# Re-spacing the layer-1 weight splits over the first two units, with the constant loads and the input-normalisation shift moved in the engine streams

A Trainium2 kernel in raw Bass, reviewed for correctness before it was run.

## The reference

~~~python
import numpy as np
import jax
import jax.numpy as jnp
def _softmax(x, axis=-1):
    return jax.nn.softmax(x, axis=axis)
def _gelu(x):
    return jax.nn.gelu(x, approximate=True)
def _silu(x):
    return jax.nn.silu(x)
def _sigmoid(x):
    return jax.nn.sigmoid(x)
def _layernorm(x, axis=-1, eps=1e-5):
    m = jnp.mean(x, axis=axis, keepdims=True)
    v = jnp.var(x, axis=axis, keepdims=True)
    return (x - m) / jnp.sqrt(v + eps)
def _scatter_add(tgt, idx, src, axis=0):
    return tgt.at[idx].add(src)
def _segment_sum(src, seg, n):
    return jax.ops.segment_sum(src, seg, n)
kernel_name = 'mk_adj_preln_d1_adj_768_d8fa71'
def setup_inputs(seed: int = 0):
    np.random.seed(seed)
    _w = jnp.asarray
    def _rec_inputs():
        import jax
        import jax.numpy as jnp
        _gk = jax.random.key(seed)
        x = -0.0004039 + 1 * jax.random.normal(jax.random.fold_in(_gk, 1), (128, 64, 768), jnp.float32)
        _w = (1.0 + jnp.arange(64, dtype=jnp.float32)) ** -0.5
        _w = _w / _w.mean()
        _pij = jnp.clip(0.125 * _w[:, None] * _w[None, :], 0.0, 1.0)
        _a = jax.random.uniform(jax.random.fold_in(_gk, 2), (128, 64, 64)) < _pij
        _af = _a.astype(jnp.float32)
        adj = _af
        return x, adj
    x, adj = _rec_inputs()
    def _L0_gnn_setup():
        import jax, jax.numpy as jnp
        import numpy as np
        B, S, H, L = (32, 512, 768, 2)
        def _layer_norm(z, a, b, eps=0.001):
            mu = jnp.mean(z, axis=-1, keepdims=True)
            sigma = jnp.std(z, axis=-1, keepdims=True, ddof=1)
            return (z - mu) / (sigma + eps) * a + b
        key = jax.random.key(seed)
        ks = jax.random.split(key, 6)
        hidden_state = jax.random.normal(ks[0], (B, S, H), dtype=jnp.float32)
        adjacency_matrix = (jax.random.uniform(ks[1], (B, S, S)) < 0.2).astype(jnp.float32)
        W_left = 0.05 * jax.random.normal(ks[2], (L, H, H), dtype=jnp.float32)
        W_right = 0.05 * jax.random.normal(ks[3], (L, H, H), dtype=jnp.float32)
        W_lin = 0.05 * jax.random.normal(ks[4], (L, H, H), dtype=jnp.float32)
        b_lin = jnp.zeros((L, H), dtype=jnp.float32)
        ln_a = jnp.ones((L, H), dtype=jnp.float32)
        ln_b = jnp.zeros((L, H), dtype=jnp.float32)
        return {'hidden_state': hidden_state, 'adjacency_matrix': adjacency_matrix, 'W_left': W_left, 'W_right': W_right, 'W_lin': W_lin, 'b_lin': b_lin, 'ln_a': ln_a, 'ln_b': ln_b}
    _L0_gnn_all = _L0_gnn_setup()
    _L0_gnn_in = {k: v for k, v in _L0_gnn_all.items() if k in ('W_left', 'W_right', 'W_lin', 'b_lin', 'ln_a', 'ln_b', )}
    del _L0_gnn_all
    return {
        "x": x,
        "adj": adj,
        "L0_gnn_W_left": _L0_gnn_in["W_left"],
        "L0_gnn_W_right": _L0_gnn_in["W_right"],
        "L0_gnn_W_lin": _L0_gnn_in["W_lin"],
        "L0_gnn_b_lin": _L0_gnn_in["b_lin"],
        "L0_gnn_ln_a": _L0_gnn_in["ln_a"],
        "L0_gnn_ln_b": _L0_gnn_in["ln_b"],
    }
def reference(x, adj, L0_gnn_W_left, L0_gnn_W_right, L0_gnn_W_lin, L0_gnn_b_lin, L0_gnn_ln_a, L0_gnn_ln_b):
    import jax
    import jax.numpy as jnp
    def _L0_gnn_ref(hidden_state, adjacency_matrix, W_left, W_right, W_lin, b_lin, ln_a, ln_b):
        import jax, jax.numpy as jnp
        import numpy as np
        B, S, H, L = (32, 512, 768, 2)
        def _layer_norm(z, a, b, eps=0.001):
            mu = jnp.mean(z, axis=-1, keepdims=True)
            sigma = jnp.std(z, axis=-1, keepdims=True, ddof=1)
            return (z - mu) / (sigma + eps) * a + b
        temper = float(np.sqrt(H))
        adj = adjacency_matrix
        adj_tri = jnp.triu(adj, k=1)
        diag_mask = jnp.triu(adj, k=0) - adj_tri
        h = hidden_state
        for l in range(L):
            m_left = jnp.einsum('bsh,oh->bso', h, W_left[l])
            m_right = jnp.einsum('bsh,oh->bso', h, W_right[l])
            u_left = jnp.einsum('bih,bjh->bij', h, m_left) / temper
            u_right = jnp.einsum('bih,bjh->bij', h, m_right) / temper
            u = u_left * adj_tri + u_left * diag_mask + u_right * jnp.swapaxes(adj_tri, 1, 2)
            delta_exp_u = jnp.exp(u) * adj
            attention = delta_exp_u / (jnp.sum(delta_exp_u, axis=2, keepdims=True) + 1e-10)
            h_lin = jnp.einsum('bsh,oh->bso', h, W_lin[l]) + b_lin[l]
            ctx = jnp.matmul(attention, h_lin)
            h = jax.nn.relu(_layer_norm(ctx, ln_a[l], ln_b[l]))
        return h
    h = jnp.maximum(_layernorm(x, axis=-1), 0.0)
    x = x + _L0_gnn_ref(h, adj, L0_gnn_W_left, L0_gnn_W_right, L0_gnn_W_lin, L0_gnn_b_lin, L0_gnn_ln_a, L0_gnn_ln_b)
    return x
_drawn_inputs = setup_inputs
def setup_inputs(seed=0):
    import zlib
    import numpy as np
    out = dict(_drawn_inputs(seed))
    spreads = {'L0_gnn_b_lin': (0.0, 0.1), 'L0_gnn_ln_a': (1.0, 0.2), 'L0_gnn_ln_b': (0.0, 0.1)}
    factors = {}
    for name, (base, spread) in spreads.items():
        noise = np.random.default_rng([zlib.crc32(name.encode()), seed]).standard_normal(out[name].shape)
        drawn = base * np.exp(spread * noise) if base else spread * noise
        out[name] = jnp.asarray(drawn.astype(out[name].dtype))
    for name, factor in factors.items():
        out[name] = (out[name] * factor).astype(out[name].dtype)
    return out
~~~

## The kernel before

This version passed the check below.

~~~python
from contextlib import ExitStack
import concourse.bass as bass
from concourse import mybir
P = 128
F32 = mybir.dt.float32
F16 = mybir.dt.float16
ALU = mybir.AluOpType
ACT = mybir.ActivationFunctionType
W_SCALE = 2.0 ** 6
ATT_SCALE = 2.0 ** 11
LN_X_EPS = 1e-5
LN_EPS = 1e-3
DEN_EPS = 1e-10
def wait(eng, sem, count):
    if isinstance(count, int) and count <= 0:
        return
    eng.wait_ge(sem, count)
def build(nc, x, adj, adjt, wt, b_lin, ln_a, ln_b, out):
    GRAPHS, S, _ = adj.shape
    H = x.shape[1]
    K = H // P
    HALF = H // 2
    PAIRS = 4
    ROWS = PAIRS * P
    GG = 2 * PAIRS
    NGROUP = GRAPHS // GG
    ITER = NGROUP // 2
    TEMPER_INV = 1.0 / float(H) ** 0.5
    STD_FIX = (H / (H - 1.0)) ** 0.5
    MB = 2 * K
    VH = 2 * PAIRS
    X_STEP = 6
    WCH = 6 * K
    WSLOT = 4
    with ExitStack() as ctx:
        def sb(name, shape, dt=F32):
            return ctx.enter_context(nc.sbuf_tensor(name, shape, dt))
        def sem(name):
            return ctx.enter_context(nc.semaphore(name))
        w_hi = [sb(f"w_hi{m}", [P, K, H], F16) for m in range(6)]
        w_lo = [sb(f"w_lo{m}", [P, K, H], F16) for m in range(6)]
        ht_hi = [sb(f"ht_hi{i}", [P, K, ROWS], F16) for i in range(2)]
        ht_lo = [sb(f"ht_lo{i}", [P, K, ROWS], F16) for i in range(2)]
        mt_hi = [sb(f"mt_hi{i}", [P, GG, 2, S], F16) for i in range(2)]
        mt_lo = [sb(f"mt_lo{i}", [P, GG, 2, S], F16) for i in range(2)]
        v_hi = sb("v_hi", [P, PAIRS, H], F16)
        v_lo = sb("v_lo", [P, PAIRS, H], F16)
        att_hi = sb("att_hi", [P, PAIRS, P], F16)
        att_lo = sb("att_lo", [P, PAIRS, P], F16)
        norm_rows = [sb(f"norm_rows{i}", [P, H]) for i in range(2)]
        res_rows = [sb(f"res_rows{i}", [P, H]) for i in range(2)]
        x_in = [sb(f"x_in{i}", [P, H]) for i in range(2)]
        h_hi = [sb(f"h_hi{i}", [P, H], F16) for i in range(2)]
        h_lo = [sb(f"h_lo{i}", [P, H], F16) for i in range(2)]
        b_lin_bc = [sb(f"b_lin_bc{l}", [P, H]) for l in range(2)]
        a_bc = [sb(f"a_bc{l}", [P, H]) for l in range(2)]
        b_bc = [sb(f"b_bc{l}", [P, H]) for l in range(2)]
        v_sum = [sb(f"v_sum{i}", [P, HALF]) for i in range(2)]
        mask = sb("mask", [P, GG, S])
        adj_e = sb("adj_e", [P, PAIRS, S])
        um = sb("um", [P, GG, S])
        u_shift = sb("u_shift", [P, PAIRS, S])
        den = u_shift
        e_t = sb("e_t", [P, PAIRS, S])
        tri = sb("tri", [P, S])
        block_ones = sb("block_ones", [P, P])
        half_pow = sb("half_pow", [P, 1])
        neg_half_pow = sb("neg_half_pow", [P, 1])
        x_bn = sb("x_bn", [P, PAIRS, 2, 6])
        x_mv = sb("x_mv", [P, PAIRS, 2])
        x_var = sb("x_var", [P, PAIRS])
        x_scale = sb("x_scale", [P, PAIRS])
        x_bias = sb("x_bias", [P, PAIRS])
        c_bn = sb("c_bn", [P, PAIRS, 2, 6])
        c_mv = sb("c_mv", [P, PAIRS, 2])
        c_sd = sb("c_sd", [P, PAIRS])
        c_den = sb("c_den", [P, PAIRS])
        c_scale = sb("c_scale", [P, PAIRS])
        carrier = sb("carrier", [P, 1])
        c_bias = sb("c_bias", [P, PAIRS])
        first_h = [(h_hi[i][:], h_lo[i][:]) for i in range(2)]
        for t in x_in:
            halves = t[:].bitcast(F16)
            first_h.append((halves[:, 0:H], halves[:, H:2 * H]))
        w_stage = [t[:] for t in (res_rows[0], res_rows[1], norm_rows[0], norm_rows[1])]
        for t in (v_hi, v_lo):
            halves = t[:].rearrange("p a h -> p (a h)").bitcast(F32)
            w_stage += [halves[:, 0:H], halves[:, H:2 * H]]
        w_stage += [x_in[0][:], x_in[1][:]]
        x_stage = []
        for t in (ht_hi[1], ht_lo[1]):
            halves = t[:].rearrange("p a h -> p (a h)").bitcast(F32)
            x_stage += [halves[:, 0:H], halves[:, H:2 * H]]
        ps_w = [ctx.enter_context(nc.psum_tensor(f"ps_w{i}", [P, 512], F32)) for i in range(4)]
        ps_s = ctx.enter_context(nc.psum_tensor("ps_s", [P, GG, S], F32))
        ps_s_flat = ps_s[:].rearrange("p g r -> p (g r)")
        ps_x = ctx.enter_context(nc.psum_tensor("ps_x", [P, 512], F32))
        ps_c = [ctx.enter_context(nc.psum_tensor(f"ps_c{i}", [P, 512], F32)) for i in range(2)]
        s_const = sem("const_in")
        s_w = [sem(f"w_in{i}") for i in range(len(w_stage))]
        s_w_first = [sem(f"w_first_in{i}") for i in range(WSLOT)]
        s_x0_in = [sem(f"x_stage_in{i}") for i in range(PAIRS)]
        s_x_in = [sem(f"x_rows_in{i}") for i in range(2)]
        s_res_in = [sem(f"res_rows_in{i}") for i in range(2)]
        s_out = [sem(f"out_stored{i}") for i in range(2)]
        s_adj_in = sem("adj_in")
        s_adje_in = sem("adj_e_in")
        s_setup = sem("pool_setup")
        s_clear = sem("att_cleared")
        s_w_hi = sem("w_hi_done")
        s_w_lo = sem("w_lo_done")
        s_x_bn = sem("x_bn_done")
        s_x_mv = sem("x_mv_done")
        s_x_var = sem("x_var_done")
        s_x_scale = sem("x_scale_done")
        s_x_bias = sem("x_bias_done")
        s_x_norm = sem("x_norm_done")
        s_m = sem("m_done")
        s_m_hi = sem("m_hi_done")
        s_m_lo = sem("m_lo_done")
        s_s = sem("scores_done")
        s_mask = sem("mask_done")
        s_um = sem("um_done")
        s_shift = sem("u_shift_done")
        s_u = sem("u_done")
        s_exp = sem("exp_done")
        s_e = sem("e_done")
        s_den = sem("den_done")
        s_den_rd = sem("den_read")
        s_recip = sem("recip_done")
        s_att = sem("att_done")
        s_att_hi = sem("att_hi_done")
        s_att_lo = sem("att_lo_done")
        s_v = sem("v_done")
        s_v_sum = sem("v_sum_done")
        s_v_hi = sem("v_hi_done")
        s_v_lo = sem("v_lo_done")
        s_av = sem("av_done")
        s_c_bn = sem("c_bn_done")
        s_c_mv = sem("c_mv_done")
        s_c_sd = sem("c_sd_done")
        s_c_den = sem("c_den_done")
        s_c_scale = sem("c_scale_done")
        s_c_bias = sem("c_bias_done")
        s_norm = sem("norm_done")
        s_na = sem("norm_times_a_done")
        s_nb = sem("norm_plus_b_done")
        s_h_hi = sem("h_hi_done")
        s_h_lo = sem("h_lo_done")
        s_final = sem("final_done")
        s_ht = [sem(f"ht_in{i}") for i in range(2)]
        s_ht_first = [sem(f"ht_first_in{p}") for p in range(PAIRS)]
        s_carrier = sem("sync_carrier")
        def all_units(eng, unit):
            unit(0, 0)
            unit(1, 0)
            with eng.Fori(0, ITER - 1) as i:
                unit(2, i)
                unit(3, i)
                unit(0, i + 1)
                unit(1, i + 1)
            unit(2, ITER - 1)
            unit(3, ITER - 1)
        def has_context(pos, it):
            return not (pos == 0 and isinstance(it, int) and it == 0)
        def transposes(pos):
            return pos in (1, 2)
        def finals(pos, it):
            return pos in (0, 3) and has_context(pos, it)
        def is_last(pos, it):
            return pos == 3 and isinstance(it, int) and it == ITER - 1
        def last_banks(p):
            return (ps_c[0], ps_c[1]) if p % 2 == 0 else (ps_s_flat, ps_x)
        def final_group(pos, it):
            return 2 * it if pos == 3 else 2 * it - 1
        def prepares(pos, it):
            return pos == 0 or (pos == 3 and not (isinstance(it, int) and it == ITER - 1))
        def prepared_group(pos, it):
            return 2 * it + 1 if pos == 0 else 2 * it + 2
        LAYER1_STEPS = [(0, 2 + i) for i in range(10)] + [(1, 8 + i) for i in range(8)]
        SECOND = 3 * K + [n for n, _ in LAYER1_STEPS].index(1)
        def chunks_at(pos, it, step):
            if not (isinstance(it, int) and it == 0):
                return []
            return [3 * K + i for i, at in enumerate(LAYER1_STEPS) if at == (pos, step)]
        w_slot = [c % (2 * WSLOT) if c < 4 * WSLOT else c % WSLOT if c < SECOND else (0, 1, 8, 9)[(c - SECOND) % 4]
                  for c in range(WCH)]
        w_before = [max([b for b in range(c) if w_slot[b] == w_slot[c]], default=-1) for c in range(WCH)]
        w_turn = [1 if c < WSLOT else w_slot[WSLOT:c + 1].count(w_slot[c]) for c in range(WCH)]
        w_in = s_w_first + [s_w[w_slot[c]] for c in range(WSLOT, WCH)]
        def load_weights(eng, c):
            if w_slot[c] >= 2 * WSLOT and w_before[c] < 0:
                eng.wait_ge(s_h_lo, 2 * PAIRS)
            wait(eng, s_w_lo, w_before[c] + 1)
            m, k = c // K, c % K
            eng.dma_start(w_stage[w_slot[c]], wt[m, k * P:(k + 1) * P, :]).then_inc(w_in[c], 16)
        FIRST_ORDER = [(0, 0), (1, 0)]
        for o in range(K - 2):
            FIRST_ORDER += [(o, 1), (o + 2, 0)]
        FIRST_ORDER += [(K - 2, 1), (K - 1, 1)]
        def m_block(first, j):
            if not first:
                return j // 2, j % 2, ps_w[j % 4], j + 1
            o, side = FIRST_ORDER[j]
            return o, side, (ps_w + ps_c)[o] if side == 0 else ps_w[o % 2], K * side + o + 1
        def m_read(first, o, side):
            return FIRST_ORDER.index((o, side)) + 1 if first else 2 * o + side + 1
        block = ctx.enter_context(nc.Block())
        @block.sync
        def _(sp):
            def load_x(g, n, q):
                if isinstance(n, int) and n == 0 and q < 2:
                    sp.wait_ge(s_ht_first[q + 2], 32)
                else:
                    sp.wait_ge(s_h_lo, PAIRS * (n + 1) + max(q - 1, 0))
                sp.dma_start(x_in[q % 2][:], x[bass.ds(g * ROWS + q * P, P), :]).then_inc(s_x_in[q % 2], 16)
            def load_res(G, p):
                wait(sp, s_out[p % 2], 32 * G + 16 * (p // 2))
                sp.dma_start(res_rows[p % 2][:], x[bass.ds(G * ROWS + p * P, P), :]).then_inc(s_res_in[p % 2], 16)
            def store(G, p):
                wait(sp, s_final, PAIRS * G + p + 1)
                sp.dma_start(out[bass.ds(G * ROWS + p * P, P), :], res_rows[p % 2][:]).then_inc(s_out[p % 2], 16)
            def transpose(pos, it, p):
                n = 4 * it + pos
                sp.wait_ge(s_h_lo, PAIRS * (n + 1) + p + 1)
                sp.sem_inc(s_carrier, 1)
                if p == 0 and has_context(pos, it):
                    sp.wait_ge(s_v, VH * n)
                    sp.sem_inc(s_carrier, 1)
                for src, dst in ((h_hi, ht_hi), (h_lo, ht_lo)):
                    sp.dma_start_transpose(dst[(pos + 1) % 2][:, :, p * P:(p + 1) * P], src[p % 2][:]
                                           ).then_inc(s_ht[p % 2], 16)
            def load_adj(pos, it):
                n = 4 * it + pos
                g = 2 * it + pos % 2
                wait(sp, s_um, n)
                sp.dma_start(mask[0:S, :, :], adjt[bass.ds(g * GG, GG), :, :].rearrange("g j i -> j g i")
                             ).then_inc(s_adj_in, 16)
                sp.dma_start(mask[S:P, :, :], adj[bass.ds(g * GG, GG), :, :].rearrange("g j i -> j g i")
                             ).then_inc(s_adj_in, 16)
                wait(sp, s_e, 2 * n)
                of_pair = adjt[bass.ds(g * GG, GG), :, :].rearrange("(p s) j i -> s j p i", s=2)
                for s in range(2):
                    sp.dma_start(adj_e[s * S:(s + 1) * S, :, :], of_pair[s]).then_inc(s_adje_in, 16)
            def unit(pos, it):
                load_adj(pos, it)
                fin, pre = finals(pos, it), prepares(pos, it)
                G, g = final_group(pos, it), prepared_group(pos, it)
                n = 4 * it + pos
                if transposes(pos):
                    for p in range(PAIRS):
                        transpose(pos, it, p)
                if pos == 3:
                    wait(sp, s_w_lo, WCH)
                if pre:
                    load_x(g, n, 0)
                    load_x(g, n, 1)
                if fin:
                    load_res(G, 0)
                    load_res(G, 1)
                    store(G, 0)
                    load_res(G, 2)
                    store(G, 1)
                    load_res(G, 3)
                    store(G, 2)
                if pre:
                    transpose(pos, it, 0)
                    load_x(g, n, 2)
                if fin:
                    store(G, 3)
                if pre:
                    transpose(pos, it, 1)
                    load_x(g, n, 3)
                    transpose(pos, it, 2)
                    transpose(pos, it, 3)
            for q in range(PAIRS):
                sp.dma_start(x_stage[q], x[q * P:(q + 1) * P, :]).then_inc(s_x0_in[q], 16)
                if q == 1:
                    for c in range(2):
                        load_weights(sp, c)
            for p in range(PAIRS):
                sp.wait_ge(s_h_hi, p + 1)
                sp.dma_start_transpose(ht_hi[0][:, :, p * P:(p + 1) * P], first_h[p][0]).then_inc(s_ht_first[p], 16)
                if p == 0:
                    for c in range(2, WSLOT):
                        load_weights(sp, c)
                sp.wait_ge(s_h_lo, p + 1)
                sp.dma_start_transpose(ht_lo[0][:, :, p * P:(p + 1) * P], first_h[p][1]).then_inc(s_ht_first[p], 16)
            for l in range(2):
                sp.dma_start(b_lin_bc[l][:], b_lin[l:l + 1, :].broadcast_to([P, H])).then_inc(s_const, 16)
                sp.dma_start(a_bc[l][:], ln_a[l:l + 1, :].broadcast_to([P, H])).then_inc(s_const, 16)
                sp.dma_start(b_bc[l][:], ln_b[l:l + 1, :].broadcast_to([P, H])).then_inc(s_const, 16)
            all_units(sp, unit)
            G = NGROUP - 1
            load_res(G, 0)
            load_res(G, 1)
            for p in range(PAIRS):
                store(G, p)
                if p + 2 < PAIRS:
                    load_res(G, p + 2)
            for i in range(2):
                wait(sp, s_out[i], 32 * NGROUP)
        @block.gpsimd
        def _(pool):
            steps = [0]
            def finish(ins):
                steps[0] += 1
                ins.then_inc(s_setup, 1)
                pool.wait_ge(s_setup, steps[0])
            finish(nc.gpsimd.memset(half_pow[:], 0.5))
            finish(nc.gpsimd.memset(neg_half_pow[:], -0.5))
            finish(nc.gpsimd.memset(tri[:], 1.0))
            finish(nc.gpsimd.affine_select(out=tri[0:S, :], in_=tri[0:S, :], compare_op=ALU.is_ge, fill=0.0,
                                           base=0, pattern=[[-1, S]], channel_multiplier=1))
            finish(nc.gpsimd.affine_select(out=tri[S:P, :], in_=tri[S:P, :], compare_op=ALU.is_gt, fill=0.0,
                                           base=0, pattern=[[1, S]], channel_multiplier=-1))
            finish(nc.gpsimd.memset(block_ones[:], 0.0))
            finish(nc.gpsimd.memset(block_ones[0:S, 0:S], 1.0))
            finish(nc.gpsimd.memset(block_ones[S:P, S:P], 1.0))
            def x_stats(g, q):
                pool.wait_ge(s_x_var, PAIRS * g + q + 1)
                nc.gpsimd.tensor_tensor(x_scale[:, q:q + 1], x_var[:, q:q + 1], neg_half_pow[:], ALU.pow
                                        ).then_inc(s_x_scale, 1)
            def context_stats(c, p):
                pool.wait_ge(s_c_mv, c + 1)
                nc.gpsimd.tensor_tensor(c_sd[:, p:p + 1], c_mv[:, p, 1:2], half_pow[:], ALU.pow).then_inc(s_c_sd, 1)
            def unit(pos, it):
                n = 4 * it + pos
                pool.wait_ge(s_adj_in, 32 * n + 32)
                nc.gpsimd.tensor_tensor(mask[:], mask[:], tri[:].unsqueeze(1).broadcast_to([P, GG, S]),
                                        ALU.mult).then_inc(s_mask, 1)
                if not has_context(pos, it):
                    q = 0
                    for c in range(3 * K, SECOND + WSLOT):
                        while q < PAIRS and (w_slot[c] >= 2 * WSLOT or
                                             (0, X_STEP + 2 * q) <= LAYER1_STEPS[max(c - WSLOT - 3 * K, 0)]):
                            x_stats(prepared_group(pos, it), q)
                            q += 1
                        load_weights(pool, c)
                    assert q == PAIRS
                    return
                for p in range(PAIRS):
                    context_stats(4 * (n - 1) + p, p)
                if prepares(pos, it):
                    for q in range(PAIRS):
                        x_stats(prepared_group(pos, it), q)
                if isinstance(it, int) and n == 1:
                    for c in range(SECOND + WSLOT, WCH):
                        load_weights(pool, c)
            for q in range(PAIRS):
                x_stats(0, q)
                if q >= 2:
                    load_weights(pool, WSLOT + q - 2)
            for c in range(WSLOT + 2, 3 * K):
                load_weights(pool, c)
            all_units(pool, unit)
            for p in range(PAIRS):
                context_stats(4 * (4 * ITER - 1) + p, p)
        @block.scalar
        def _(act):
            def split_weights(c):
                m, k = c // K, c % K
                act.wait_ge(w_in[c], 16 * w_turn[c])
                nc.scalar.activation(w_hi[m][:, k, :], w_stage[w_slot[c]], ACT.Copy, scale=W_SCALE
                                     ).then_inc(s_w_hi, 1)
            def h_hi_part(rows, u, p):
                act.wait_ge(s_ht[p % 2], 32 * (2 * (u - 1) + p // 2))
                nc.scalar.activation(h_hi[p % 2][:], rows, ACT.Relu).then_inc(s_h_hi, 1)
            def x_norm(g, u, q):
                first = isinstance(g, int) and g == 0
                rows, high = (x_stage[q], first_h[q][0]) if first else (x_in[q % 2][:], h_hi[q % 2][:])
                scale, bias = x_scale[:, q:q + 1], x_bias[:, q:q + 1]
                if not first:
                    wait(act, s_ht[q % 2], 32 * (2 * (u - 1) + q // 2))
                act.wait_ge(s_x_bias, PAIRS * g + q + 1)
                nc.scalar.activation(high, rows, ACT.Relu, scale=scale, bias=bias).then_inc(s_h_hi, 1)
                act.wait_ge(s_h_hi, PAIRS * u + q + 1)
                nc.scalar.activation(rows, rows, ACT.Relu, scale=scale, bias=bias).then_inc(s_x_norm, 1)
            def norm(c, p, slot_wait, banks=ps_c):
                if p >= 2:
                    act.wait_ge(*slot_wait)
                act.wait_ge(s_c_bias, c + 1)
                for i in range(2):
                    ins = nc.scalar.activation(norm_rows[p % 2][:, i * HALF:(i + 1) * HALF], banks[i][:, 0:HALF],
                                               ACT.Identity, scale=c_scale[:, p:p + 1], bias=c_bias[:, p:p + 1])
                ins.then_inc(s_norm, 1)
            def last_norm(p):
                norm(4 * (4 * ITER - 1) + p, p, (s_final, PAIRS * (NGROUP - 1) + p - 1), last_banks(p))
            def prepare(pos, it, step):
                q = (step - X_STEP) // 2
                if prepares(pos, it) and 0 <= q < PAIRS and (step - X_STEP) % 2 == 1:
                    x_norm(prepared_group(pos, it), 4 * it + pos + 1, q)
            def unit(pos, it):
                n = 4 * it + pos
                first = isinstance(it, int) and n == 0
                for j in range(MB):
                    o, side, bank, ended = m_block(first, j)
                    act.wait_ge(s_m, MB * n + ended)
                    if side == 0:
                        wait(act, s_s, K * n + o - 1)
                    nc.scalar.activation(mt_hi[o % 2][:, :, side, :],
                                         bank[:].rearrange("f (g r) -> f g r", r=S), ACT.Copy,
                                         scale=1.0 / W_SCALE).then_inc(s_m_hi, 1)
                    if transposes(pos) and j in (3, 5, 7, 9):
                        p = (j - 3) // 2
                        act.wait_ge(s_nb, 4 * (n - 1) + p + 1)
                        h_hi_part(norm_rows[p % 2][:], n + 1, p)
                    if has_context(pos, it) and j in (2, 4, 6, 8):
                        if isinstance(it, int) and n == 1:
                            act.wait_ge(s_w_lo, SECOND)
                        p = j // 2 - 1
                        norm(4 * (n - 1) + p, p,
                             (s_final, PAIRS * final_group(pos, it) + p - 1) if finals(pos, it) else
                             (s_h_lo, PAIRS * (n + 1) + p - 1))
                    prepare(pos, it, j)
                    for c in chunks_at(pos, it, j):
                        split_weights(c)
                for h in range(VH):
                    act.wait_ge(s_v_sum, VH * n + h + 1)
                    if h == 0:
                        wait(act, s_av, 4 * n)
                    nc.scalar.activation(v_hi[:, h // 2, (h % 2) * HALF:(h % 2 + 1) * HALF], v_sum[h % 2][:],
                                         ACT.Copy).then_inc(s_v_hi, 1)
                    if h == 0:
                        act.wait_ge(s_um, n + 1)
                        nc.scalar.copy(u_shift[0:S, :, :], um[S:P, 0::2, :]).then_inc(s_shift, 1)
                        nc.scalar.copy(u_shift[S:P, :, :], um[0:S, 1::2, :]).then_inc(s_shift, 1)
                        act.wait_ge(s_u, 2 * n + 2)
                        nc.scalar.activation(e_t[:], u_shift[:], ACT.Exp, scale=TEMPER_INV).then_inc(s_exp, 1)
                    prepare(pos, it, MB + h)
                    for c in chunks_at(pos, it, MB + h):
                        split_weights(c)
                    if is_last(pos, it) and h == VH - 1:
                        last_norm(0)
            x_norm(0, 0, 0)
            x_norm(0, 0, 1)
            split_weights(0)
            split_weights(1)
            x_norm(0, 0, 2)
            split_weights(2)
            x_norm(0, 0, 3)
            split_weights(3)
            for c in range(4, 3 * K):
                split_weights(c)
            act.wait_ge(s_const, 6 * 16)
            all_units(act, unit)
            for p in range(1, PAIRS):
                last_norm(p)
        @block.vector
        def _(dve):
            def carry_wait():
                nc.vector.memset(carrier[:], 0.0)
            def split_weights(c):
                m, k = c // K, c % K
                dve.wait_ge(s_w_hi, c + 1)
                nc.vector.scalar_tensor_tensor(w_lo[m][:, k, :], w_stage[w_slot[c]], W_SCALE, w_hi[m][:, k, :],
                                               ALU.mult, ALU.subtract).then_inc(s_w_lo, 1)
            def x_row_stats(g, q):
                if isinstance(g, int) and g == 0:
                    rows = x_stage[q]
                    dve.wait_ge(s_x0_in[q], 16)
                else:
                    rows = x_in[q % 2][:]
                    dve.wait_ge(s_x_in[q % 2], 32 * g + 16 * (q // 2) - 16)
                for i in range(2):
                    nc.vector.bn_stats(x_bn[:, q, i, :], rows[:, i * HALF:(i + 1) * HALF]).then_inc(s_x_bn, 1)
                dve.wait_ge(s_x_bn, 8 * g + 2 * q + 2)
                carry_wait()
                nc.vector.bn_aggr(x_mv[:, q, :], x_bn[:, q, :, :].rearrange("p a b -> p (a b)")).then_inc(s_x_mv, 1)
                dve.wait_ge(s_x_mv, PAIRS * g + q + 1)
                nc.vector.tensor_scalar(x_var[:, q:q + 1], x_mv[:, q, 1:2], LN_X_EPS, None, ALU.add
                                        ).then_inc(s_x_var, 1)
            def x_shift(g, q):
                dve.wait_ge(s_x_scale, PAIRS * g + q + 1)
                nc.vector.scalar_tensor_tensor(x_bias[:, q:q + 1], x_mv[:, q, 0:1], -1.0, x_scale[:, q:q + 1],
                                               ALU.mult, ALU.mult).then_inc(s_x_bias, 1)
            def h_lo_part(u, p):
                dve.wait_ge(s_h_hi, PAIRS * u + p + 1)
                nc.vector.scalar_tensor_tensor(h_lo[p % 2][:], norm_rows[p % 2][:], 0.0, h_hi[p % 2][:],
                                               ALU.max, ALU.subtract).then_inc(s_h_lo, 1)
            def x_lo(g, q):
                rows, (high, low) = ((x_stage[q], first_h[q]) if isinstance(g, int) and g == 0 else
                                     (x_in[q % 2][:], (h_hi[q % 2][:], h_lo[q % 2][:])))
                dve.wait_ge(s_x_norm, PAIRS * g + q + 1)
                nc.vector.tensor_tensor(low, rows, high, ALU.subtract).then_inc(s_h_lo, 1)
            def context_stats(c, p, banks=ps_c):
                dve.wait_ge(s_av, c + 1)
                for i in range(2):
                    nc.vector.bn_stats(c_bn[:, p, i, :], banks[i][:, 0:HALF]).then_inc(s_c_bn, 1)
                dve.wait_ge(s_c_bn, 2 * c + 2)
                carry_wait()
                nc.vector.bn_aggr(c_mv[:, p, :], c_bn[:, p, :, :].rearrange("p a b -> p (a b)")).then_inc(s_c_mv, 1)
            def context_scale(c, p):
                dve.wait_ge(s_c_sd, c + 1)
                nc.vector.tensor_scalar(c_den[:, p:p + 1], c_sd[:, p:p + 1], STD_FIX, LN_EPS * ATT_SCALE,
                                        ALU.mult, ALU.add).then_inc(s_c_den, 1)
                dve.wait_ge(s_c_den, c + 1)
                nc.vector.reciprocal(c_scale[:, p:p + 1], c_den[:, p:p + 1]).then_inc(s_c_scale, 1)
                dve.wait_ge(s_c_scale, c + 1)
                nc.vector.scalar_tensor_tensor(c_bias[:, p:p + 1], c_mv[:, p, 0:1], -1.0, c_scale[:, p:p + 1],
                                               ALU.mult, ALU.mult).then_inc(s_c_bias, 1)
            def affine(c, p, layer):
                rows = norm_rows[p % 2]
                dve.wait_ge(s_norm, c + 1)
                nc.vector.tensor_tensor(rows[:], rows[:], a_bc[layer][:], ALU.mult).then_inc(s_na, 1)
                dve.wait_ge(s_na, c + 1)
                nc.vector.tensor_tensor(rows[:], rows[:], b_bc[layer][:], ALU.add).then_inc(s_nb, 1)
            def final(c, G, p):
                affine(c, p, 1)
                res = res_rows[p % 2]
                dve.wait_ge(s_nb, c + 1)
                dve.wait_ge(s_res_in[p % 2], 32 * G + 16 * (p // 2) + 16)
                nc.vector.scalar_tensor_tensor(res[:], norm_rows[p % 2][:], 0.0, res[:], ALU.max, ALU.add
                                               ).then_inc(s_final, 1)
            def v_lo_part(n, h):
                dve.wait_ge(s_v_hi, VH * n + h + 1)
                at = slice((h % 2) * HALF, (h % 2 + 1) * HALF)
                nc.vector.tensor_tensor(v_lo[:, h // 2, at], v_sum[h % 2][:], v_hi[:, h // 2, at], ALU.subtract
                                        ).then_inc(s_v_lo, 1)
            LAST = 4 * (4 * ITER - 1)
            def last_stats(p):
                context_stats(LAST + p, p, last_banks(p))
                context_scale(LAST + p, p)
            def prepare(pos, it, step):
                q, odd = divmod(step - X_STEP, 2)
                if prepares(pos, it):
                    if 1 <= q <= PAIRS and not odd:
                        x_lo(prepared_group(pos, it), q - 1)
                    if 0 <= q < PAIRS:
                        (x_shift if odd else x_row_stats)(prepared_group(pos, it), q)
            def unit(pos, it):
                n = 4 * it + pos
                layer = pos // 2
                first = isinstance(it, int) and n == 0
                for j in range(MB):
                    o, side, bank, _ = m_block(first, j)
                    dve.wait_ge(s_m_hi, MB * n + j + 1)
                    nc.vector.scalar_tensor_tensor(mt_lo[o % 2][:, :, side, :],
                                                   bank[:].rearrange("f (g r) -> f g r", r=S),
                                                   1.0 / W_SCALE,
                                                   mt_hi[o % 2][:, :, side, :], ALU.mult, ALU.subtract
                                                   ).then_inc(s_m_lo, 1)
                    if has_context(pos, it) and j in (2, 4, 6, 8):
                        context_scale(4 * (n - 1) + j // 2 - 1, j // 2 - 1)
                    if has_context(pos, it) and j in (1, 3, 5, 7):
                        context_stats(4 * (n - 1) + j // 2, j // 2)
                    if transposes(pos) and j in (3, 5, 7, 9):
                        affine(4 * (n - 1) + (j - 3) // 2, (j - 3) // 2, 0)
                    if transposes(pos) and j in (4, 6, 8, 10):
                        p = (j - 4) // 2
                        h_lo_part(n + 1, p)
                    if finals(pos, it) and j in (3, 5, 7, 9):
                        p = (j - 3) // 2
                        final(4 * (n - 1) + p, final_group(pos, it), p)
                    prepare(pos, it, j)
                    for c in chunks_at(pos, it, j - 1):
                        split_weights(c)
                for h in range(VH):
                    if h >= 1:
                        v_lo_part(n, h - 1)
                    dve.wait_ge(s_v, VH * n + h + 1)
                    nc.vector.scalar_tensor_tensor(v_sum[h % 2][:], ps_w[h % 4][:, 0:HALF], 1.0 / W_SCALE,
                                                   b_lin_bc[layer][:, (h % 2) * HALF:(h % 2 + 1) * HALF],
                                                   ALU.mult, ALU.add).then_inc(s_v_sum, 1)
                    if h == 0:
                        dve.wait_ge(s_s, K * n + K)
                        dve.wait_ge(s_mask, n + 1)
                        nc.vector.tensor_tensor(um[:], ps_s[:], mask[:], ALU.mult).then_inc(s_um, 1)
                        for s in range(2):
                            at = slice(s * S, (s + 1) * S)
                            dve.wait_ge(s_shift, 2 * n + 1 + s)
                            nc.vector.tensor_tensor(u_shift[at, :, :], um[at, s::2, :], u_shift[at, :, :], ALU.add
                                                    ).then_inc(s_u, 1)
                    if h == 1:
                        dve.wait_ge(s_exp, n + 1)
                        dve.wait_ge(s_adje_in, 32 * n + 32)
                        nc.vector.tensor_tensor(e_t[:], e_t[:], adj_e[:], ALU.mult).then_inc(s_e, 2)
                    if h == 4:
                        dve.wait_ge(s_den, n + 1)
                        nc.vector.tensor_scalar(den[:], ps_x[:, 0:PAIRS * S].rearrange("p (a b) -> p a b", b=S),
                                                DEN_EPS, None, ALU.add).then_inc(s_den_rd, 1)
                        dve.wait_ge(s_den_rd, n + 1)
                        nc.vector.reciprocal(den[:], den[:]).then_inc(s_recip, 1)
                        dve.wait_ge(s_recip, n + 1)
                        nc.vector.scalar_tensor_tensor(e_t[:], e_t[:], ATT_SCALE, den[:], ALU.mult, ALU.mult
                                                       ).then_inc(s_att, 1)
                        dve.wait_ge(s_att, n + 1)
                        for s in range(2):
                            at = slice(s * S, (s + 1) * S)
                            nc.vector.tensor_copy(att_hi[at, :, at], e_t[at, :, :]).then_inc(s_att_hi, 1)
                        for s in range(2):
                            at = slice(s * S, (s + 1) * S)
                            dve.wait_ge(s_att_hi, 2 * n + 1 + s)
                            nc.vector.tensor_tensor(att_lo[at, :, at], e_t[at, :, :], att_hi[at, :, at],
                                                    ALU.subtract).then_inc(s_att_lo, 1)
                    prepare(pos, it, MB + h)
                    for c in chunks_at(pos, it, MB + h - 1):
                        split_weights(c)
                    if is_last(pos, it) and h == VH - 1:
                        last_stats(0)
                v_lo_part(n, VH - 1)
            nc.vector.memset(att_hi[:], 0.0).then_inc(s_clear, 1)
            nc.vector.memset(att_lo[:], 0.0).then_inc(s_clear, 1)
            dve.wait_ge(s_clear, 2)
            x_row_stats(0, 0)
            x_row_stats(0, 1)
            x_shift(0, 0)
            x_shift(0, 1)
            x_lo(0, 0)
            x_row_stats(0, 2)
            x_lo(0, 1)
            x_shift(0, 2)
            split_weights(0)
            x_row_stats(0, 3)
            x_shift(0, 3)
            split_weights(1)
            x_lo(0, 2)
            split_weights(2)
            x_lo(0, 3)
            split_weights(3)
            for c in range(4, 3 * K):
                split_weights(c)
            dve.wait_ge(s_const, 6 * 16)
            all_units(dve, unit)
            for p in range(1, PAIRS):
                last_stats(p)
                final(LAST + p - 1, NGROUP - 1, p - 1)
            final(LAST + PAIRS - 1, NGROUP - 1, PAIRS - 1)
        @block.tensor
        def _(pe):
            def three_passes(ps, pieces, sem, weights_moving=False):
                last = len(pieces) - 1
                for i, (st_hi, st_lo, mv_hi, mv_lo) in enumerate(pieces):
                    nc.tensor.matmul(ps, st_hi, mv_hi, start=(i == 0), stop=False)
                    nc.tensor.matmul(ps, st_hi, mv_lo, start=False, stop=False)
                    ins = nc.tensor.matmul(ps, st_lo, mv_hi, start=False, stop=(i == last))
                if sem is not None:
                    ins.then_inc(sem, 1)
            def scores(n, buf, o, first):
                pe.wait_ge(s_m_lo, MB * n + m_read(first, o, 1))
                if o == 0:
                    wait(pe, s_um, n)
                for q in range(GG):
                    at = slice(q * S, (q + 1) * S)
                    m_hi = mt_hi[o % 2][:, q, :, :].rearrange("f s r -> f (s r)")
                    m_lo = mt_lo[o % 2][:, q, :, :].rearrange("f s r -> f (s r)")
                    for i, (m, h) in enumerate(((m_hi, ht_hi), (m_hi, ht_lo), (m_lo, ht_hi))):
                        ins = nc.tensor.matmul(ps_s[:, q, :], m, h[buf][:, o, at],
                                               start=(o == 0 and q == 0 and i == 0), stop=(o == K - 1 and i == 2),
                                               skip_group_check=True)
                ins.then_inc(s_s, 1)
            def context_of(p, banks):
                for i in range(2):
                    at = slice(i * HALF, (i + 1) * HALF)
                    three_passes(banks[i][:, 0:HALF],
                                 [(att_hi[:, p, :], att_lo[:, p, :], v_hi[:, p, at], v_lo[:, p, at])],
                                 s_av if i == 1 else None)
            def context(c, p, n):
                if p == 0:
                    pe.wait_ge(s_att_lo, 2 * n)
                    pe.wait_ge(s_v_lo, VH * n)
                wait(pe, s_norm, c)
                context_of(p, ps_c)
            def last_context(p):
                n = 4 * ITER - 1
                if p == 0:
                    pe.wait_ge(s_att_lo, 2 * n + 2)
                pe.wait_ge(s_v_lo, VH * n + 2 * (p + 1))
                pe.wait_ge(s_norm, PAIRS * n + max(p - 1, 0))
                context_of(p, last_banks(p))
            def unit(pos, it):
                n = 4 * it + pos
                buf = pos % 2
                layer = pos // 2
                first = isinstance(it, int) and n == 0
                hh, hl = ht_hi[buf], ht_lo[buf]
                if first:
                    for p in range(PAIRS):
                        pe.wait_ge(s_ht_first[p], 32)
                        at = slice(p * P, (p + 1) * P)
                        for k in range(K):
                            pe.wait_ge(s_w_lo, k + 1)
                            for o in range(K):
                                of = slice(o * P, (o + 1) * P)
                                bank = (ps_w + ps_c)[o][:, at]
                                nc.tensor.matmul(bank, w_hi[0][:, k, of], hh[:, k, at],
                                                 start=(p == 0 and k == 0), stop=False, skip_group_check=True)
                                nc.tensor.matmul(bank, w_hi[0][:, k, of], hl[:, k, at], start=False, stop=False,
                                                 skip_group_check=True)
                                ins = nc.tensor.matmul(bank, w_lo[0][:, k, of], hh[:, k, at], start=False,
                                                       stop=(k == K - 1), skip_group_check=True)
                                if p == PAIRS - 1 and k == K - 1:
                                    ins.then_inc(s_m, 1)
                    pe.wait_ge(s_w_lo, 2 * K)
                else:
                    for i in range(2):
                        pe.wait_ge(s_ht[i], 64 * n)
                    if layer == 1:
                        pe.wait_ge(s_w_lo, WCH)
                for j in range(MB):
                    o, side = j // 2, j % 2
                    m = 3 * layer + side
                    bank = ps_w[o % 2] if first else ps_w[j % 4]
                    if first:
                        if side == 0:
                            continue
                        pe.wait_ge(s_m_lo, m_read(True, o, 0) if o < 2 else m_read(True, o - 2, 1))
                    elif j < 4:
                        wait(pe, s_v_sum, VH * n - 3 + j)
                    else:
                        pe.wait_ge(s_m_lo, MB * n + j - 3)
                    three_passes(bank[:],
                                 [(w_hi[m][:, k, o * P:(o + 1) * P], w_lo[m][:, k, o * P:(o + 1) * P],
                                   hh[:, k, :], hl[:, k, :]) for k in range(K)], s_m)
                    if side == 1 and o >= 1:
                        scores(n, buf, o - 1, first)
                    if has_context(pos, it) and j in (1, 3, 5, 7):
                        context(4 * (n - 1) + j // 2, j // 2, n)
                if first:
                    pe.wait_ge(s_w_lo, 3 * K)
                for h in range(VH):
                    if h < 4:
                        pe.wait_ge(s_m_lo, MB if first else MB * n + MB - 3 + h)
                    else:
                        pe.wait_ge(s_v_sum, VH * n + h - 3)
                    m = 3 * layer + 2
                    rows = slice(h // 2 * P, (h // 2 + 1) * P)
                    cols = slice((h % 2) * HALF, (h % 2 + 1) * HALF)
                    three_passes(ps_w[h % 4][:, 0:HALF],
                                 [(hh[:, k, rows], hl[:, k, rows], w_hi[m][:, k, cols], w_lo[m][:, k, cols])
                                  for k in range(K)], s_v)
                    if h == 0:
                        scores(n, buf, K - 1, first)
                    if h == 3:
                        pe.wait_ge(s_e, 2 * n + 2)
                        wait(pe, s_den_rd, n)
                        nc.tensor.matmul(ps_x[:, 0:PAIRS * S], block_ones[:], e_t[:].rearrange("p a b -> p (a b)"),
                                         start=True, stop=True).then_inc(s_den, 1)
                    if is_last(pos, it) and h >= VH - 2:
                        last_context(h - 6)
            pe.wait_ge(s_setup, 8)
            pe.wait_ge(s_clear, 2)
            all_units(pe, unit)
            last_context(2)
            last_context(3)
def kernel(**inputs):
    import numpy as np
    import concourse.bacc as bacc
    from concourse.bass_utils import run_bass_kernel_spmd
    x = np.asarray(inputs["x"])
    adj = np.asarray(inputs["adj"])
    B, S, H = x.shape
    rows = np.ascontiguousarray(x.reshape(B * S, H))
    wt = np.stack([np.asarray(inputs[f"L0_gnn_{n}"]) for n in ("W_left", "W_right", "W_lin")], axis=1)
    wt = np.ascontiguousarray(wt.transpose(0, 1, 3, 2).reshape(-1, H, H))
    arrays = {
        "x_rows": rows,
        "adj": np.ascontiguousarray(adj),
        "adj_t": np.ascontiguousarray(adj.transpose(0, 2, 1)),
        "w_t": wt,
        "b_lin": np.ascontiguousarray(inputs["L0_gnn_b_lin"]),
        "ln_a": np.ascontiguousarray(inputs["L0_gnn_ln_a"]),
        "ln_b": np.ascontiguousarray(inputs["L0_gnn_ln_b"]),
    }
    nc = bacc.Bacc("TRN2", target_bir_lowering=False, num_devices=1)
    aps = [nc.dram_tensor(n, a.shape, mybir.dt.from_np(a.dtype), kind="ExternalInput").ap() for n, a in arrays.items()]
    out = nc.dram_tensor("out", (B * S, H), F32, kind="ExternalOutput").ap()
    build(nc, *aps, out)
    r = run_bass_kernel_spmd(nc, [arrays], core_ids=[0])
    return r.results[0]["out"].reshape(B, S, H)
~~~

## The change

The change spreads the eighteen layer-1 weight chunks over steps of the first two units where ScalarE and VectorE have more slack: eight chunks in unit 0 and ten in unit 1. It delays the broadcast loads of bias and layer-norm constants until the first twelve weight chunks are split, so that they do not compete with the weight stream. VectorE then waits for the constants only just before their first use. The per-row shift for the next group is issued earlier in each step, so that ScalarE gets its bias sooner.

~~~diff
--- before.py
+++ after.py
@@ -176,9 +176,10 @@
         def prepares(pos, it):
             return pos == 0 or (pos == 3 and not (isinstance(it, int) and it == ITER - 1))
         def prepared_group(pos, it):
             return 2 * it + 1 if pos == 0 else 2 * it + 2
-        LAYER1_STEPS = [(0, 2 + i) for i in range(10)] + [(1, 8 + i) for i in range(8)]
+        LAYER1_STEPS = ([(0, i) for i in (1, 2, 3, 4, 5, 14, 17, 18)]
+                        + [(1, i) for i in (4, 6, 8, 10, 11, 13, 14, 15, 16, 17)])
         SECOND = 3 * K + [n for n, _ in LAYER1_STEPS].index(1)
         def chunks_at(pos, it, step):
             if not (isinstance(it, int) and it == 0):
                 return []
@@ -285,8 +286,9 @@
                     for c in range(2, WSLOT):
                         load_weights(sp, c)
                 sp.wait_ge(s_h_lo, p + 1)
                 sp.dma_start_transpose(ht_lo[0][:, :, p * P:(p + 1) * P], first_h[p][1]).then_inc(s_ht_first[p], 16)
+            sp.wait_ge(s_w_lo, 2 * K)
             for l in range(2):
                 sp.dma_start(b_lin_bc[l][:], b_lin[l:l + 1, :].broadcast_to([P, H])).then_inc(s_const, 16)
                 sp.dma_start(a_bc[l][:], ln_a[l:l + 1, :].broadcast_to([P, H])).then_inc(s_const, 16)
                 sp.dma_start(b_bc[l][:], ln_b[l:l + 1, :].broadcast_to([P, H])).then_inc(s_const, 16)
@@ -441,9 +443,8 @@
             x_norm(0, 0, 3)
             split_weights(3)
             for c in range(4, 3 * K):
                 split_weights(c)
-            act.wait_ge(s_const, 6 * 16)
             all_units(act, unit)
             for p in range(1, PAIRS):
                 last_norm(p)
         @block.vector
@@ -522,13 +523,17 @@
                 context_stats(LAST + p, p, last_banks(p))
                 context_scale(LAST + p, p)
             def prepare(pos, it, step):
                 q, odd = divmod(step - X_STEP, 2)
-                if prepares(pos, it):
-                    if 1 <= q <= PAIRS and not odd:
+                if prepares(pos, it) and not odd:
+                    if 1 <= q <= PAIRS:
                         x_lo(prepared_group(pos, it), q - 1)
                     if 0 <= q < PAIRS:
-                        (x_shift if odd else x_row_stats)(prepared_group(pos, it), q)
+                        x_row_stats(prepared_group(pos, it), q)
+            def prepare_shift(pos, it, step):
+                q, odd = divmod(step - X_STEP, 2)
+                if prepares(pos, it) and odd and 0 <= q < PAIRS:
+                    x_shift(prepared_group(pos, it), q)
             def unit(pos, it):
                 n = 4 * it + pos
                 layer = pos // 2
                 first = isinstance(it, int) and n == 0
@@ -539,8 +544,9 @@
                                                    bank[:].rearrange("f (g r) -> f g r", r=S),
                                                    1.0 / W_SCALE,
                                                    mt_hi[o % 2][:, :, side, :], ALU.mult, ALU.subtract
                                                    ).then_inc(s_m_lo, 1)
+                    prepare_shift(pos, it, j)
                     if has_context(pos, it) and j in (2, 4, 6, 8):
                         context_scale(4 * (n - 1) + j // 2 - 1, j // 2 - 1)
                     if has_context(pos, it) and j in (1, 3, 5, 7):
                         context_stats(4 * (n - 1) + j // 2, j // 2)
@@ -557,12 +563,15 @@
                         split_weights(c)
                 for h in range(VH):
                     if h >= 1:
                         v_lo_part(n, h - 1)
+                    if first and h == 0:
+                        dve.wait_ge(s_const, 6 * 16)
                     dve.wait_ge(s_v, VH * n + h + 1)
                     nc.vector.scalar_tensor_tensor(v_sum[h % 2][:], ps_w[h % 4][:, 0:HALF], 1.0 / W_SCALE,
                                                    b_lin_bc[layer][:, (h % 2) * HALF:(h % 2 + 1) * HALF],
                                                    ALU.mult, ALU.add).then_inc(s_v_sum, 1)
+                    prepare_shift(pos, it, MB + h)
                     if h == 0:
                         dve.wait_ge(s_s, K * n + K)
                         dve.wait_ge(s_mask, n + 1)
                         nc.vector.tensor_tensor(um[:], ps_s[:], mask[:], ALU.mult).then_inc(s_um, 1)
@@ -619,9 +628,8 @@
             x_lo(0, 3)
             split_weights(3)
             for c in range(4, 3 * K):
                 split_weights(c)
-            dve.wait_ge(s_const, 6 * 16)
             all_units(dve, unit)
             for p in range(1, PAIRS):
                 last_stats(p)
                 final(LAST + p - 1, NGROUP - 1, p - 1)
~~~

## The check

The check is the build for the chip, then a run in the instruction-level simulator with its race detector on. The run must end, and the outputs must be finite and agree with the reference within bounds. The ways it can end:

A. it passes
B. a data race: two accesses to the same memory (SBUF, PSUM or DRAM) that nothing orders, a PSUM bank conflict among them
C. a semaphore race: a wait that different increments can meet, or an increment or clear that is not ordered with a wait and can change what the wait sees
D. deadlock or hang: instructions wait on each other for ever, whether the build finds the cycle, the simulator stops, or the run times out
E. NaN or inf turns up in an output or on the way
F. wrong values: finite, but they differ from the reference by more than the check allows
G. a read of memory that was never written or still holds another tile's data, or an access out of bounds
H. the build refuses the kernel: no space, an operand or instruction that the hardware rules do not allow, or a check of the builder such as low-precision accumulation
I. the chip stops the program with an error

## The review, before the run

**Constants.** `sp.wait_ge(s_w_lo, 2 * K)` needs chunks 0 to 11. SP loads 0 to 3 before that wait and Pool loads 4 to 17, none of which depends on a later SP instruction, so the wait can be met. `b_lin_bc`, `a_bc` and `b_bc` are read by VectorE alone. Their first read is the `v_sum` instruction of unit 0, behind `dve.wait_ge(s_const, 6 * 16)`, and `affine` runs from unit 1 on. Dropping ScalarE's wait is safe.

**Step coverage.** VectorE handles step s one step late, through `chunks_at(pos, it, j - 1)` and `MB + h - 1`, so it covers steps up to 18. The largest new step is 18. The list still has 18 entries, one per chunk.

**Shift.** `prepare_shift` covers the same odd steps 7, 9, 11 and 13, after the `x_row_stats` of the even step before. The order within x_mv, x_scale and x_bias is unchanged.

**Slots.** The new `SECOND` is 18 + 8 = 26 (it was 28). Chunks 16 to 25 use `c % WSLOT`, and from 26 the slots are 0, 1, 8, 9 in rotation. Chunks 24 and 25 therefore sit in slots 0 and 1, and 26 and 27 take slots 0 and 1 again. So `w_before[26]` is 24 and `w_before[27]` is 25, a distance of two. With `SECOND` at 28 the distance was four, because 28 is a multiple of `WSLOT`. The reuse itself is guarded by `wait(eng, s_w_lo, w_before[c] + 1)`, so no data race follows. `norm_rows` last stages chunk 23, and unit 1 waits for `SECOND` = 26 splits before its first norm, which is enough.

**Least trusted place: Pool's unit 0.** It interleaves loads with `x_stats` under the test `(0, X_STEP + 2 * q) <= LAYER1_STEPS[max(c - WSLOT - 3 * K, 0)]`. That index assumes that chunk c reuses the slot of chunk c − 4. The loop runs c = 18 to 29:

- c = 18 to 25: the indexed steps are (0,1) to (0,4), all below (0,6), so no `x_stats` is issued. The waits reach at most `s_w_lo` ≥ 22 (chunk 21, step 4) and are met.
- c = 26: index 4 gives (0,5). (0,6) <= (0,5) is false, so still no `x_stats`. `load_weights(pool, 26)` then waits for `s_w_lo` ≥ 25, which needs chunk 24. Chunk 24 is entry 6, step (0,17).
- c = 27: index 5 gives (0,14), and only here would all four `x_stats` be issued.

VectorE in unit 0 reaches j = 6, runs `x_row_stats(1, 0)` and splits chunk 22, leaving `s_w_lo` at 23. At j = 7 `prepare_shift` calls `x_shift(1, 0)`, which waits for `s_x_scale` ≥ 4·1 + 0 + 1 = 5. The four preamble calls give 4, and the fifth increment is the `x_stats(1, 0)` that Pool has not issued.

Pool waits for chunk 24, VectorE would split it only at step 18, and VectorE is held at step 7 by Pool. Each engine runs its stream in order, and `s_x_scale` has no other incrementer. ScalarE stops at step 7 too, in `x_norm`, on `s_x_bias` ≥ 5. SP waits on `s_h_lo` ≥ 5. PE runs dry after them. This is the unsatisfiable set of semaphore waits that the Trainium skill's "Debugging Trainium Hangs" lists as a hang cause.

In the old version c = 26 indexed (0,6), which released q = 0 before its load waited on chunk 22 at that step. The old schedule therefore held together. Indexing by `w_before[c]` would release all four here.

**Earlier failures.** Up to step 7, apart from the constants and the shift above, the changed order on ScalarE and VectorE is splits at steps 1 to 5, each behind `w_in`, `s_w_hi` and `s_w_lo`. Shapes, dtypes, PSUM banks and numerics are untouched, so nothing should fail before the stall.

Chances: A 2%, B 1%, C 1%, D 94%, E 0.3%, F 0.7%, G 0.4%, H 0.4%, I 0.2%.

Forecast: D

## The result

The version deadlocked.

~~~text
DeadlockException: Deadlock detected!
simulate(): machine quiescent with 55 timeline(s) still parked — deadlock:
  core 0 I-2151: parked on SemWait { wait: SyncWait { sync_type: semaphore, id: 134, ant_name: Some("x_scale_done"), wait_mode: sem_ge_imm, wait_value: Some(5), wait_reg: None }, receive_overhead_ns: 7 }
  core 0 I-2153: parked on DeviceAcquire { device: Engine { engine: DVE, component: WAIT_STAGE }, role: OTHER, parts: DeviceParts { mask: 65535, mode: 0 } }
  core 0 I-2155: parked on DeviceAcquire { device: Engine { engine: DVE, component: WAIT_STAGE }, role: OTHER, parts: DeviceParts { mask: 65535, mode: 0 } }
  core 0 I-2157: parked on DeviceAcquire { device: Engine { engine: DVE, component: WAIT_STAGE }, role: OTHER, parts: DeviceParts { mask: 65535, mode: 0 } }
  core 0 I-2158: parked on DeviceAcquire { device: Engine { engine: DVE, component: WAIT_STAGE }, role: OTHER, parts: DeviceParts { mask: 65535, mode: 0 } }
  core 0 I-2160: parked on DeviceAcquire { device: Engine { engine: DVE, component: WAIT_STAGE }, role: OTHER, parts: DeviceParts { mask: 65535, mode: 0 } }
  core 0 I-2161: parked on DeviceAcquire { device: Engine { engine: DVE, component: WAIT_STAGE }, role: OTHER, parts: DeviceParts { mask: 65535, mode: 0 } }
  core 0 I-2163: parked on DeviceAcquire { device: Engine { engine: DVE, component: WAIT_STAGE }, role: OTHER, parts: DeviceParts { mask: 65535, mode: 0 } }
  core 0 I-2165: parked on DeviceAcquire { device: Engine { engine: DVE, component: WAIT_STAGE }, role: OTHER, parts: DeviceParts { mask: 65535, mode: 0 } }
  core 0 I-2173: parked on DeviceAcquire { device: Engine { engine: DVE, component: ISSUE_QUEUE }, role: OTHER, parts: DeviceParts { mask: 65535, mode: 0 } }
  core 0 I-4610: parked on DeviceAcquire { device: Engine { engine: PE, component: WAIT_STAGE }, role: OTHER, parts: DeviceParts { mask: 65535, mode: 0 } }
  core 0 I-4610: parked on SemWait { wait: SyncWait { sync_type: semaphore, id: 139, ant_name: Some("m_lo_done"), wait_mode: sem_ge_imm, wait_value: Some(9), wait_reg: None }, receive_overhead_ns: 29 }
  core 0 I-4611: parked on DeviceAcquire { device: Engine { engine: PE, component: WAIT_STAGE }, role: OTHER, parts: DeviceParts { mask: 65535, mode: 0 } }
  core 0 I-4612: parked on DeviceAcquire { device: Engine { engine: PE, component: WAIT_STAGE }, role: OTHER, parts: DeviceParts { mask: 65535, mode: 0 } }
  core 0 I-4613: parked on DeviceAcquire { device: Engine { engine: PE, component: WAIT_STAGE }, role: OTHER, parts: DeviceParts
~~~

## The repair

A later version passed the same check. Against the failing version:

~~~diff
--- before.py
+++ after.py
@@ -335,16 +335,17 @@
                     q = 0
                     for c in range(3 * K, SECOND + WSLOT):
                         while q < PAIRS and (w_slot[c] >= 2 * WSLOT or
-                                             (0, X_STEP + 2 * q) <= LAYER1_STEPS[max(c - WSLOT - 3 * K, 0)]):
+                                             (0, X_STEP + 2 * q) <= LAYER1_STEPS[max(w_before[c] - 3 * K, 0)]):
                             x_stats(prepared_group(pos, it), q)
                             q += 1
                         load_weights(pool, c)
                     assert q == PAIRS
                     return
-                for p in range(PAIRS):
-                    context_stats(4 * (n - 1) + p, p)
-                if prepares(pos, it):
-                    for q in range(PAIRS):
+                for step in range(MB + VH):
+                    if step % 2 == 1 and step // 2 < PAIRS:
+                        context_stats(4 * (n - 1) + step // 2, step // 2)
+                    q, odd = divmod(step - X_STEP, 2)
+                    if prepares(pos, it) and not odd and 0 <= q < PAIRS:
                         x_stats(prepared_group(pos, it), q)
                 if isinstance(it, int) and n == 1:
                     for c in range(SECOND + WSLOT, WCH):
~~~

## Which parts matter

Each of these was run through the same check:

- only the part of the repair at lines 338 to 338 (from `(0, X_STEP + 2 * q) <= LAYER1_STEPS[max(c - WSLOT - 3 * K, 0)]):`) of the failing version: deadlocked, as before
- only the part of the repair at lines 344 to 347 (from `for p in range(PAIRS):`) of the failing version: deadlocked, as before

## Why

**First cycle, unit 0.** Pool's test `(0, X_STEP + 2 * q) <= LAYER1_STEPS[max(c - WSLOT - 3 * K, 0)]` takes the occupant that chunk c replaces to be c − 4. The new `LAYER1_STEPS` moves `SECOND` from 28 to 26. From 26 on, slots run `(0, 1, 8, 9)[(c - SECOND) % 4]`, so chunk 26 replaces chunk 24.

Pool's code order is: loads 18 to 25, load 26, the four `x_stats` (released only when c = 27 is tested), load 27. For c = 26 the test compares (0, 6) with entry 4, (0, 5), so nothing is released. `wait(eng, s_w_lo, w_before[c] + 1)` then asks for 25. That includes the split of chunk 24, entry 6, step (0, 17).

VectorE's code order is: the step 6 `x_row_stats`, the split of chunk 22 (`s_w_lo` at 23), the eighth `s_m_lo` increment at j = 7, `x_shift(1, 0)`, and far later the split of chunk 24. The shift waits for `s_x_scale` ≥ 4·1 + 0 + 1 = 5. The preamble gave 4, and the fifth is Pool's unissued `x_stats(1, 0)`. VectorE waits for Pool, and Pool for VectorE.

The tool shows this: `x_scale_done` with `wait_value: Some(5)`. PE is parked on `m_lo_done` at 9, one more than VectorE's eight. Pool's line is not in the printed excerpt.

**Second cycle, later units.** `prepare_shift(pos, it, j)` now stands before `context_stats` within a step. Before the change, the shift came after it, in `prepare`. Take unit 3 with it = 0 (n = 3, g = 2). At j = 7 VectorE's order is `x_shift(2, 0)`, then `context_stats` with c = 11. Pool's failing order is all four `context_stats`, then all `x_stats`. Pool's fourth waits for `s_c_mv` ≥ 12, which VectorE supplies only after its shift. The shift waits for `s_x_scale` ≥ 9, which Pool supplies only afterwards. The first cycle hides this one.

**The repair.** Indexing by `w_before[c]` compares against chunk 24's (0, 17) at c = 26, so all four `x_stats` precede that load. The rewritten Pool loop issues `x_stats` for q = 0 at step 6 and the fourth `context_stats` at step 7, matching VectorE's order. Both remove real cycles and neither silences a check.

Each part alone still deadlocked, so this repair needs both. With only the loop part, the unit 0 cycle is untouched. With only line 338, the unit 3 cycle accounts for the result. Neither partial run's parked list is shown, so that second location comes from the code.

Both repair hunks matter. The delayed constant loads and the moved `s_const` wait are not touched by the repair and stand in the version that passed. Moving `prepare_shift` back below `context_stats` might replace the loop rewrite; not run.

## On a chip

It would hang on a chip as well: VectorE and Pool each run their streams in order and the waits can never be met, so the execute would end in a timeout. This rests on the code and on the Trainium skill's "Debugging Trainium Hangs", which lists an unsatisfiable set of semaphore waits as a hang cause; no chip run is shown.

## The review in hindsight

The letter and the stall were right. The deciding step was counting Pool's loop at c = 26: `w_before[26]` is 24, the indexed entry is (0, 5), no `x_stats` is released, and `s_x_scale` stays at 4 against a wait for 5. The tool parked VectorE on exactly that value.

There is a real omission. Under "Shift" the review says `prepare_shift` "covers the same odd steps 7, 9, 11 and 13" and that "The order within x_mv, x_scale and x_bias is unchanged." Both statements hold, but that section checked the shift only against its own chain. The review set the shift against Pool's unit 0 loop, but not against `context_stats` in the same step, nor against Pool's loop in the later units, which runs all four `context_stats` before any `x_stats`. Writing out j = 7 of unit 3 for VectorE and Pool side by side would have shown the second cycle.

For that reason the remark "Indexing by `w_before[c]` would release all four here" holds for unit 0 but is not a full repair: the run with only that line still deadlocked.

## What to carry to other kernels

When a schedule table or slot map changes, look for tests elsewhere that encode the old reuse distance as a constant, and recompute them from the actual previous occupant. When a wait moves earlier within a step, compare its new place with every other signal that the same two engines exchange, in each kind of unit and not only the first. One deadlock can hide another, so after a fix to the reported wait, trace the later units again.
